# A change to a kernel

A Trainium2 kernel in Tile for eight cores. Each change is traced through the code before it is run; then its result is given, and at the end why.

## The inputs

From the reference program:

~~~python
kernel_name = 'mk_adj_resnorm_d1_adj_r2_423bc6'
~~~

The reference program's inputs, by name, type and shape, before any split over the cores:

~~~text
x: bfloat16 [16, 512, 384]
adj: bfloat16 [16, 512, 512]
L0_gnn_wq: bfloat16 [384, 384]
L0_gnn_bq: bfloat16 [384]
L0_gnn_wk: bfloat16 [384, 384]
L0_gnn_bk: bfloat16 [384]
L0_gnn_wv: bfloat16 [384, 384]
L0_gnn_bv: bfloat16 [384]
L0_gnn_wo: bfloat16 [384, 384]
L0_gnn_bo: bfloat16 [384]
L0_gnn_w1: bfloat16 [384, 1536]
L0_gnn_b1: bfloat16 [1536]
L0_gnn_w2: bfloat16 [1536, 384]
L0_gnn_b2: bfloat16 [384]
L0_gnn_alpha1: bfloat16 [384]
L0_gnn_gamma1: bfloat16 [384]
L0_gnn_alpha2: bfloat16 [384]
L0_gnn_gamma2: bfloat16 [384]
~~~

## The kernel

This version passes the check below.

~~~python
from contextlib import ExitStack
from concourse import bass, mybir
from concourse.libnrt import PhysicalAddress, get_dma_mask_from_physical, logical_to_physical_core_id
from concourse.masks import make_identity
AF = mybir.ActivationFunctionType
ALU = mybir.AluOpType
BF = mybir.dt.bfloat16
F32 = mybir.dt.float32
ET = mybir.EngineType
NB = 2
N = 512
D = 384
H = 8
DH = 48
F = 1536
KC = D // 128
FB = F // 128
TB = N // 128
EPS = 1e-6
LN_EPS = 1e-5
SCALE = DH ** -0.5
P = "L0_gnn_"
POOL_MULTS = ((0, 0, 1), (0, 1, 0), (0, 1, 2), (0, 2, 0), (0, 3, 0), (1, 0, 0), (1, 0, 2), (1, 1, 0), (1, 1, 2), (1, 2, 0))
def input_shard_spec():
    c = ("core_a", "core_b", "hbm")
    return {"x": (c, None, None), "adj": (c, None, None)}
def _phys(logical, node):
    return logical_to_physical_core_id(logical, node, trn_type="TRN2")
class Kernel:
    def __init__(self, tc, ins, out):
        self.tc, self.nc, self.ins, self.out = tc, tc.nc, ins, out
    def mm(self, name):
        return self.ps.tile([128, 512], F32, name=name, tag="mm", bufs=3)
    def mmb(self, name):
        return self.ps.tile([128, 512], BF, name=name, tag="mm", bufs=3)
    def load_inputs(self):
        nc, ins, c = self.nc, self.ins, self.const
        self.x = [c.tile([128, TB, D], BF, name=f"x{b}") for b in range(NB)]
        self.adjTa = self.att.tile([128, NB, TB, N], BF, name="adjT")
        self.adjT = [self.adjTa[:, b] for b in range(NB)]
        self.xT = [c.tile([128, KC, N], BF, name=f"xT{b}") for b in range(NB)]
        self.ident = c.tile([128, 128], BF, name="ident")
        warm = c.tile([128, N], BF, name="warm")
        nc.vector.memset(warm[:], 0.0)
        self.warm = warm
        make_identity(nc, self.ident[:])
        q = nc.sync
        def lx(b):
            q.dma_start(out=self.x[b][:], in_=ins["x"][b].rearrange("(j p) d -> p j d", p=128))
        def la(b):
            q.dma_start_transpose(out=self.adjT[b], in_=ins["adj"][b])
        def lw(name, kc, n, pool=None, **kw):
            t = (c if pool is None else pool).tile([128, kc, n], BF, name=name, **kw)
            q.dma_start(out=t[:], in_=ins[P + name].rearrange("(c p) n -> p c n", p=128))
            return t
        wq0 = lw("wq", KC, D, self.att)
        q.dma_start_transpose(out=self.xT[0][:], in_=ins["x"][0])
        wk0 = lw("wk", KC, D, self.att)
        rows = [c.tile([32, 128], BF, name=f"rows{i}") for i in range(2)]
        self.rows = rows
        for t in rows:
            nc.vector.memset(t[:], 0.0)
        a = nc.scalar
        for i, nm in enumerate(("bq", "bk")):
            a.dma_start(
                out=rows[0][4 * i:4 * i + 4, :].rearrange("r (s e) -> r s e", s=2)[:, :, 0:DH],
                in_=ins[P + nm].rearrange("(r s e) -> r s e", s=2, e=DH),
            )
        for o, nm in ((0, "b1"), (12, "alpha1"), (15, "gamma1"), (18, "bv")):
            e = o + (FB if nm == "b1" else KC)
            a.dma_start(out=rows[1][o:e, :], in_=ins[P + nm].rearrange("(r e) -> r e", e=128))
        la(0)
        self.wv = lw("wv", KC, D)
        self.wo = lw("wo", KC, D)
        bc = {}
        for nm in ("bo", "gamma2", "b2", "alpha2", "alpha1", "gamma1"):
            bc[nm] = c.tile([128, D], BF, name=nm + "_bc")
        self.bc = bc
        def lbc(*nms):
            for nm in nms:
                q.dma_start(out=bc[nm][:], in_=ins[P + nm][:].partition_broadcast(128))
        lbc("bo")
        q.dma_start_transpose(out=self.xT[1][:], in_=ins["x"][1])
        lx(0)
        la(1)
        lx(1)
        lbc("gamma2", "alpha1", "gamma1", "b2", "alpha2")
        self.w1 = lw("w1", KC, F)
        self.w2 = lw("w2", FB, D)
        scratch = self.sm.tile([128, 1], F32, name="scratch")
        nc.scalar.activation(scratch[:], warm[:, 0:1], AF.Exp)
        wp = self.mm("warm_ps")
        for _ in range(11):
            nc.tensor.matmul(wp[:], lhsT=warm[:, 0:128], rhs=warm[:], start=True, stop=True)
        self.wq = c.tile([128, KC, H, 64], BF, name="wqp")
        self.wk = c.tile([128, KC, H, 64], BF, name="wkp")
        nc.vector.memset(self.wq[:, :, :, DH:64], 0.0)
        nc.vector.memset(self.wk[:, :, :, DH:64], 0.0)
        for src, dst in ((wq0, self.wq), (wk0, self.wk)):
            nc.vector.tensor_copy(dst[:, :, :, 0:DH], src[:].rearrange("p c (h e) -> p c h e", e=DH))
        self.cols = c.tile([128, 32], F32, name="cols")
        self.bvc = c.tile([128, KC], BF, name="bvc")
        self.eps = c.tile([128, 2], F32, name="eps")
        nc.gpsimd.memset(self.eps[:, 0:1], EPS)
        nc.gpsimd.memset(self.eps[:, 1:2], LN_EPS)
        self.nhalf = c.tile([128, TB], F32, name="nhalf")
        nc.vector.memset(self.nhalf[:], -0.5)
        self.ones = c.tile([128, 1], BF, name="ones")
        nc.vector.memset(self.ones[:], 1.0)
        self.chk = [c.tile([128, 34], F32, name=f"chk{b}") for b in range(NB)]
        self.amin = [c.tile([128, 1], F32, name=f"amin{b}") for b in range(NB)]
        self.x1T = [c.tile([128, KC, N], BF, name=f"x1T{b}") for b in range(NB)]
        self.hT = [c.tile([128, FB, N], BF, name=f"hT{b}") for b in range(NB)]
        self.ctxT = [c.tile([128, KC, N], BF, name=f"ctxT{b}") for b in range(NB)]
        self.g1b2 = c.tile([128, D], BF, name="g1b2")
        self.xr = [c.tile([128, TB, D], BF, name=f"xr{b}") for b in range(NB)]
        self.u = self.xr
        self.r = [c.tile([128, TB, D], BF, name=f"r{b}") for b in range(NB)]
        self.ctxa = c.tile([128, NB, TB, D], BF, name="ctx")
        self.ctx = [self.ctxa[:, b] for b in range(NB)]
        at = self.att
        self.qTa = at.tile([128, NB, H // 2, N], BF, name="qT")
        self.kTa = at.tile([128, NB, H // 2, N], BF, name="kT")
        self.qT = [self.qTa[:, b] for b in range(NB)]
        self.kT = [self.kTa[:, b] for b in range(NB)]
        self.expA = [at.tile([128, TB, N], BF, name=f"expA{b}") for b in range(NB)]
        self.vaa = at.tile([128, NB, TB, H, DH + 1], BF, name="va")
        self.va = [self.vaa[:, b] for b in range(NB)]
        for b in range(NB):
            nc.gpsimd.memset(self.va[b][:, :, :, DH:DH + 1], 1.0)
        self.Ps, self.es, self.okm = {}, {}, []
    def columns(self, i):
        nc = self.nc
        pr = self.mmb("rows_ps")
        nc.tensor.transpose(pr[:, 0:32], self.rows[i][:], self.ident[0:32, 0:32])
        if i == 0:
            nc.vector.tensor_copy(self.cols[:, 0:8], pr[:, 0:8])
        else:
            nc.vector.tensor_copy(self.cols[:, 8:29], pr[:, 0:21])
            nc.vector.tensor_copy(self.bvc[:], pr[:, 18:21])
    def consts_cb(self):
        nc, c = self.nc, self.const
        cp = self.mm("cb_ps")
        for k in range(KC):
            nc.tensor.matmul(cp[:, 0:D], lhsT=self.bvc[:, k:k + 1].to_broadcast([128, 128]), rhs=self.wo[:, k, :], start=k == 0, stop=k == KC - 1)
        self.cb = c.tile([128, D], BF, name="cb")
        nc.vector.tensor_add(self.cb[:], cp[:, 0:D], self.bc["bo"][:])
    def consts_xr(self, b):
        for t in range(TB):
            self.nc.gpsimd.tensor_add(self.xr[b][:, t], self.x[b][:, t], self.cb[:])
    def consts_g1b2(self):
        self.nc.gpsimd.tensor_add(self.g1b2[:], self.bc["gamma1"][:], self.bc["b2"][:])
    def resid(self, b, t):
        nc = self.nc
        nc.vector.tensor_mul(self.u[b][:, t], self.r[b][:, t], self.bc["alpha1"][:])
        nc.vector.tensor_add(self.u[b][:, t], self.u[b][:, t], self.g1b2[:])
    def consts_xg(self, b):
        for t in range(TB):
            self.nc.gpsimd.tensor_add(self.x[b][:, t], self.x[b][:, t], self.bc["gamma2"][:])
    def qk(self, b, hp, which=(0, 1)):
        nc = self.nc
        for i in which:
            w, dst, col = ((self.wq, self.qT[b], 0), (self.wk, self.kT[b], 4))[i]
            p = self.mm("qk_ps")
            for c in range(KC):
                nc.tensor.matmul(p[:], lhsT=w[:, c, 2 * hp:2 * hp + 2, :].rearrange("p h e -> p (h e)"), rhs=self.xT[b][:, c, :], start=c == 0, stop=c == KC - 1)
            bias = self.cols[:, col + hp:col + hp + 1]
            if col and (b, hp) not in ((0, 2), (0, 3), (1, 0), (1, 1), (1, 2), (1, 3)):
                nc.scalar.activation(dst[:, hp, :], p[:], AF.Identity, bias=bias)
            else:
                nc.vector.tensor_scalar(out=dst[:, hp, :], in0=p[:], scalar1=bias, scalar2=1.0 if col else SCALE, op0=ALU.add, op1=ALU.mult)
    def expa(self, b, half):
        r = slice(2 * half, 2 * half + 2)
        self.nc.scalar.activation(self.expA[b][:, r, :], self.adjT[b][:, r, :], AF.Exp, accum_out=self.chk[b][:, 32 + half:33 + half])
    def v(self, b, t):
        nc = self.nc
        p = self.mm("v_ps")
        for c in range(KC):
            nc.tensor.matmul(p[:, 0:D], lhsT=self.xT[b][:, c, t * 128:(t + 1) * 128], rhs=self.wv[:, c, :], start=c == 0, stop=c == KC - 1)
        nc.vector.tensor_copy(self.va[b][:, t, :, 0:DH], p[:, 0:D].rearrange("p (h e) -> p h e", e=DH))
    def score(self, b, hp, kb):
        nc = self.nc
        s = self.ps.tile([128, 2, 512], F32, name="s", tag="s", bufs=2)
        for hh in range(2):
            r = slice(64 * hh, 64 * hh + DH)
            nc.tensor.matmul(s[:, hh, :], lhsT=self.kT[b][r, hp, kb * 128:(kb + 1) * 128], rhs=self.qT[b][r, hp, :], start=True, stop=True)
        e = self.att.tile([128, 2, N], BF, name="e", bufs=8)
        nc.scalar.activation(e[:], s[:], AF.Exp)
        self.es[b, hp, kb] = e
    def mult(self, b, hp, kb):
        nc = self.nc
        pt = self.att.tile([128, 2, N], BF, name="pt", bufs=10)
        eng = nc.gpsimd if (b, hp, kb) in POOL_MULTS else nc.vector
        eng.tensor_mul(pt[:], self.es[b, hp, kb][:], self.expA[b][:, kb:kb + 1, :].to_broadcast([128, 2, N]))
        self.Ps[b, hp, kb] = pt
    def pv(self, b, hp, hh):
        nc = self.nc
        if hh == 0:
            self.pvt = self.ps.tile([128, 2, TB, DH + 1], F32, name="pv", tag="pv", bufs=1)
        pv = self.pvt
        if True:
            for t in range(TB):
                for i, kb in enumerate((1, 2, 0, 3)):
                    nc.tensor.matmul(pv[:, hh, t, :], lhsT=self.Ps[b, hp, kb][:, hh, t * 128:(t + 1) * 128], rhs=self.va[b][:, kb, 2 * hp + hh, :], start=i == 0, stop=i == TB - 1)
    def pv_fin(self, b, hp):
        nc, pv = self.nc, self.pvt
        rz = self.chk[b][:, 8 * hp:8 * hp + 8].rearrange("p (s t) -> p s t", s=2)
        nc.vector.reciprocal(rz, pv[:, :, :, DH])
        self.last_ctx = nc.vector.tensor_mul(
            self.ctx[b][:, :, 2 * hp * DH:(2 * hp + 2) * DH].rearrange("p t (s e) -> p t s e", s=2),
            pv[:, :, :, 0:DH].rearrange("p s t e -> p t s e"),
            rz.rearrange("p s t -> p t s").unsqueeze(3).to_broadcast([128, TB, 2, DH]),
        )
    def adj_min(self, b):
        nc = self.nc
        src = self.adjT[b].rearrange("p j k -> p (j k)")
        m = self.att.tile([128, 1024], BF, name="adjm", bufs=1)
        n = 1024
        while n >= 64:
            if n == 512:
                yield
            nc.vector.tensor_tensor(out=m[:, 0:n], in0=src[:, 0:n], in1=src[:, n:2 * n], op=ALU.min)
            src = m[:]
            n //= 2
        nc.vector.tensor_reduce(out=self.amin[b][:], in_=m[:, 0:64], axis=mybir.AxisListType.X, op=ALU.min)
    def range_check(self, b):
        nc, sm = self.nc, self.sm
        hi = sm.tile([128, 1], F32, name="rzhi", bufs=2)
        lo = sm.tile([128, 1], F32, name="rzlo", bufs=2)
        t = [sm.tile([128, 1], F32, name=f"rt{i}", bufs=2) for i in range(2)]
        okm = self.const.tile([128, 1], BF, name=f"okm{b}")
        self.okm.append(okm)
        rz = self.chk[b][:]
        nc.vector.tensor_reduce(out=hi[:], in_=rz, axis=mybir.AxisListType.X, op=ALU.max)
        nc.vector.tensor_reduce(out=lo[:], in_=rz, axis=mybir.AxisListType.X, op=ALU.min)
        nc.vector.tensor_scalar(out=t[0][:], in0=hi[:], scalar1=1e13, scalar2=None, op0=ALU.is_le)
        nc.vector.scalar_tensor_tensor(out=t[1][:], in0=lo[:], scalar=1e-30, in1=t[0][:], op0=ALU.is_ge, op1=ALU.mult)
        nc.vector.scalar_tensor_tensor(out=okm[:], in0=self.amin[b][:], scalar=-32.0, in1=t[1][:], op0=ALU.is_ge, op1=ALU.mult)
    def safe_flag(self):
        nc = self.nc
        cnt = self.const.tile([1, 1], mybir.dt.int32, name="cnt")
        p = self.mm("ok_ps")
        nc.tensor.matmul(p[0:1, 0:1], lhsT=self.okm[0][:], rhs=self.okm[1][:], start=True, stop=True)
        nc.vector.tensor_copy(cnt[:], p[0:1, 0:1])
        return cnt
    def exact_attn(self):
        nc, at = self.nc, self.att
        qT = self.qTa[:].rearrange("p b g n -> p (b g n)")
        kT = self.kTa[:].rearrange("p b g n -> p (b g n)")
        va = self.vaa[:].rearrange("p b t h e -> p (b t) (h e)")
        ctx = self.ctxa[:].rearrange("p b t d -> p (b t d)")
        adj = self.adjTa[:].rearrange("p b j k -> p (b j k)")
        for b in range(NB):
            nc.sync.dma_start(out=self.adjT[b], in_=self.ins["adj"][b].rearrange("(j p) k -> p j k", p=128))
        E1 = DH + 1
        with self.tc.For_i(0, NB, 1) as b, self.tc.For_i(0, H // 2, 1) as i:
            qh = at.tile([64, 2 * N], BF, name="xq", bufs=1)
            kh = at.tile([64, 2 * N], BF, name="xk", bufs=1)
            vh = at.tile([128, TB, 2 * E1], BF, name="xv", bufs=1)
            for hh in range(2):
                r = slice(64 * hh, 64 * hh + DH)
                o = bass.ds(b * (H // 2 * N) + i * N, N)
                nc.vector.tensor_copy(qh[0:DH, hh * N:(hh + 1) * N], qT[r, o])
                nc.vector.tensor_copy(kh[0:DH, hh * N:(hh + 1) * N], kT[r, o])
            nc.vector.tensor_copy(vh[:], va[:, bass.ds(b * TB, TB), bass.ds(i * (2 * E1), 2 * E1)])
            with self.tc.For_i(0, TB, 1) as t:
                for hh in range(2):
                    s = self.mm("xs_ps")
                    nc.tensor.matmul(s[:], lhsT=qh[0:DH, bass.ds(t * 128 + hh * N, 128)], rhs=kh[0:DH, hh * N:(hh + 1) * N], start=True, stop=True)
                    sc = at.tile([128, N], F32, name="xsc", bufs=1)
                    nc.vector.tensor_add(sc[:], s[:], adj[:, bass.ds(b * (TB * N) + t * N, N)])
                    nm = self.sm.tile([128, 1], F32, name="xnm", bufs=2)
                    nc.vector.tensor_reduce(out=nm[:], in_=sc[:], axis=mybir.AxisListType.X, op=ALU.max, negate=True)
                    e = at.tile([128, N], BF, name="xe", bufs=1)
                    nc.scalar.activation(e[:], sc[:], AF.Exp, bias=nm[:, 0:1])
                    pp = self.mmb("xp_ps")
                    for kb in range(TB):
                        nc.tensor.transpose(pp[:, kb * 128:(kb + 1) * 128], e[:, kb * 128:(kb + 1) * 128], self.ident[:])
                    pT = at.tile([128, N], BF, name="xpT", bufs=1)
                    nc.vector.tensor_copy(pT[:], pp[:])
                    o = self.mm("xo_ps")
                    for kb in range(TB):
                        nc.tensor.matmul(o[:, 0:E1], lhsT=pT[:, kb * 128:(kb + 1) * 128], rhs=vh[:, kb, hh * E1:(hh + 1) * E1], start=kb == 0, stop=kb == TB - 1)
                    rz = self.sm.tile([128, 1], F32, name="xrz", bufs=2)
                    nc.vector.reciprocal(rz[:], o[:, DH:E1])
                    nc.vector.tensor_scalar_mul(ctx[:, bass.ds(b * (TB * D) + (t * D + (i * (2 * DH) + hh * DH)), DH)], o[:, 0:DH], rz[:, 0:1])
    def fallback(self, cnt, nf):
        flag = self.nc.values_load(cnt[:], min_val=0, max_val=128)
        with self.tc.If(flag < 128, preferred_fallthrough_block=False):
            self.exact_attn()
            for c in range(KC):
                self.ctxt(0, c)
            for c in range(KC - 1):
                self.ctxt(1, c)
            for h in range(2):
                for t in (2 * h, 2 * h + 1):
                    self.wo_mm(0, t)
                    self.wo_sq(0, t)
                self.wo_rs(0)
                self.wo_sc(0, h)
            self.x1t(0)
            for f in range(nf):
                self.ffn1(0, f)
    def rstd(self, ss, n, scale, eps, name):
        nc = self.nc
        v = self.sm.tile([128, TB], F32, name=name + "v", bufs=2)
        o = self.sm.tile([128, TB], F32, name=name + "o", bufs=2)
        nc.vector.tensor_scalar(out=v[:, 0:n], in0=ss, scalar1=scale, scalar2=eps, op0=ALU.mult, op1=ALU.add)
        nc.gpsimd.tensor_tensor(out=o[:, 0:n], in0=v[:, 0:n], in1=self.nhalf[:, 0:n], op=ALU.pow)
        return o
    def ctxt(self, b, c):
        nc = self.nc
        p = self.mmb("ctxT_ps")
        for t in range(TB):
            nc.tensor.transpose(p[:, t * 128:(t + 1) * 128], self.ctx[b][:, t, c * 128:(c + 1) * 128], self.ident[:])
        nc.vector.tensor_copy(self.ctxT[b][:, c, :], p[:])
    def wo_mm(self, b, t):
        nc, r, ctxT = self.nc, self.r[b], self.ctxT[b]
        p = self.mm("wo_ps")
        tok = slice(t * 128, (t + 1) * 128)
        for c in range(KC):
            nc.tensor.matmul(p[:, 0:D], lhsT=ctxT[:, c, tok], rhs=self.wo[:, c, :], start=c == 0, stop=c == KC - 1)
        nc.vector.tensor_add(r[:, t], p[:, 0:D], self.xr[b][:, t])
    def wo_sq(self, b, t):
        if t % 2 == 0:
            self.ss = self.sm.tile([128, 2], F32, name="ss", bufs=2)
        r, ss = self.r[b][:, t], self.ss[:, t % 2:t % 2 + 1]
        if (b, t) in ((0, 0), (0, 2)):
            junk = self.act.tile([128, D], BF, name="junkv", bufs=1)
            self.nc.vector.scalar_tensor_tensor(out=junk[:], in0=r, scalar=1.0, in1=r, op0=ALU.mult, op1=ALU.mult, accum_out=ss)
        else:
            junk = self.act.tile([128, D], BF, name="junk", tag="junk", bufs=1)
            self.nc.scalar.activation(junk[:], r, AF.Square, accum_out=ss)
    def wo_rs(self, b):
        self.rs = self.rstd(self.ss[:], 2, 1.0 / D, EPS, "rs1")
    def wo_sc(self, b, h):
        r = self.r[b]
        for i in range(2):
            self.nc.vector.tensor_scalar_mul(r[:, 2 * h + i], r[:, 2 * h + i], self.rs[:, i:i + 1])
    def x1t_mm(self, b):
        nc = self.nc
        self.x1p = []
        for c in range(KC):
            p = self.mmb("x1T_ps")
            for t in range(TB):
                nc.tensor.transpose(p[:, t * 128:(t + 1) * 128], self.r[b][:, t, c * 128:(c + 1) * 128], self.ident[:])
            self.x1p.append(p)
    def x1t_ev(self, b):
        for c, p in enumerate(self.x1p):
            self.nc.vector.tensor_scalar(out=self.x1T[b][:, c, :], in0=p[:], scalar1=self.cols[:, 20 + c:21 + c], scalar2=self.cols[:, 23 + c:24 + c], op0=ALU.mult, op1=ALU.add)
    def x1t(self, b):
        self.x1t_mm(b)
        self.x1t_ev(b)
    def ffn1(self, b, f):
        nc = self.nc
        p = self.mm("f1_ps")
        for c in range(KC):
            self.f1_last = nc.tensor.matmul(p[:], lhsT=self.w1[:, c, f * 128:(f + 1) * 128], rhs=self.x1T[b][:, c, :], start=c == 0, stop=c == KC - 1)
        nc.scalar.activation(self.hT[b][:, f, :], p[:], AF.Silu, bias=self.cols[:, 8 + f:9 + f])
    def ffn2(self, b, t, y):
        nc = self.nc
        hT = self.hT[b]
        junk = self.act.tile([128, D], BF, name="junk2", tag="junk", bufs=1)
        p = self.mm("f2_ps")
        tok = slice(t * 128, (t + 1) * 128)
        for f in range(FB):
            nc.tensor.matmul(p[:, 0:D], lhsT=hT[:, f, tok], rhs=self.w2[:, f, :], start=f == 0, stop=f == FB - 1)
        r2 = self.act.tile([128, D], BF, name="r2", bufs=2)
        nc.vector.tensor_add(r2[:], p[:, 0:D], self.u[b][:, t])
        ss = self.sm.tile([128, 1], F32, name="ss2", bufs=2)
        nc.scalar.activation(junk[:], r2[:], AF.Square, accum_out=ss[:])
        y0 = self.act.tile([128, D], BF, name="y0", bufs=2)
        nc.vector.tensor_mul(r2[:], r2[:], self.bc["alpha2"][:])
        rs = self.rsqrt(b, ss[:], 1.0 / D, 0, "rs2")
        nc.vector.scalar_tensor_tensor(out=y0[:], in0=r2[:], scalar=rs[:, 0:1], in1=self.x[b][:, t], op0=ALU.mult, op1=ALU.add)
        st = self.sm.tile([128, 6], F32, name="st", bufs=2)
        mv = self.sm.tile([128, 2], F32, name="mv", bufs=2)
        nc.vector.bn_stats(out=st[:], in_=y0[:])
        nc.vector.bn_aggr(out=mv[:], in_=st[:])
        rs3 = self.rsqrt(b, mv[:, 1:2], 1.0, 1, "rs3")
        nc.vector.tensor_scalar(out=y, in0=y0[:], scalar1=mv[:, 0:1], scalar2=rs3[:, 0:1], op0=ALU.subtract, op1=ALU.mult)
    def rsqrt(self, b, ss, scale, e, name):
        nc = self.nc
        if b == 0:
            return self.rstd(ss, 1, scale, (EPS, LN_EPS)[e], name)
        v = self.sm.tile([128, 1], F32, name=name + "s", bufs=2)
        o = self.sm.tile([128, 1], F32, name=name + "r", bufs=2)
        nc.scalar.activation(v[:], ss, AF.Sqrt, scale=scale, bias=self.eps[:, e:e + 1])
        nc.vector.reciprocal(o[:], v[:])
        return o
def kernel(tc, ins, outs):
    nc = tc.nc
    out = outs[0]
    pieces = [(0, 0, 2), (0, 2, 4)] + [(1, t, t + 1) for t in range(TB)]
    with (
        tc.sbuf_pool(name="const", bufs=1) as const,
        tc.sbuf_pool(name="act", bufs=1) as act,
        tc.sbuf_pool(name="sm", bufs=1) as sm,
        tc.psum_pool(name="ps", bufs=1) as ps,
        ExitStack() as stack,
    ):
        k = Kernel(tc, ins, out)
        k.const, k.act, k.sm, k.ps = const, act, sm, ps
        pid = nc.sync.partition_id()
        y = [const.tile([128, e - s, D], BF, name=f"y{i}") for i, (b, s, e) in enumerate(pieces)]
        attpool = tc.sbuf_pool(name="att", bufs=1)
        k.att = attpool.__enter__()
        k.load_inputs()
        def L(f, *args):
            return lambda: f(*args)
        def q(b, hp):
            return L(k.qk, b, hp, [0])
        def kk(b, hp):
            return L(k.qk, b, hp, [1])
        def v(b, t):
            return L(k.v, b, t)
        def pv(b, hp, hh):
            return L(k.pv, b, hp, hh)
        def fin(b, hp):
            return L(k.pv_fin, b, hp)
        def f1(b, f):
            return L(k.ffn1, b, f)
        def flag():
            k.cnt = k.safe_flag()
        amins = [k.adj_min(b) for b in range(NB)]
        def am(b):
            return L(next, amins[b], None)
        def bind(f):
            return lambda *args: L(f, *args)
        wo, wosq, wors, wosc, ctxt, x1t, xr, xg, ea, u, rc = map(bind, (
            k.wo_mm, k.wo_sq, k.wo_rs, k.wo_sc, k.ctxt, k.x1t, k.consts_xr, k.consts_xg, k.expa, k.resid, k.range_check,
        ))
        cols1, cb, g1b2 = L(k.columns, 1), k.consts_cb, k.consts_g1b2
        M = None
        def warm():
            p = k.mm("warm_ps")
            for _ in range(3):
                nc.tensor.matmul(p[:], lhsT=k.warm[:, 0:128], rhs=k.warm[:], start=True, stop=True)
        steps = [
            [ea(0, 0), ea(0, 1), v(0, 0), q(0, 2), M, kk(0, 2), M],
            [v(0, 1), v(0, 2), M, v(0, 3), M],
            [q(0, 3), M, kk(0, 3), M],
            [pv(0, 0, 0), M, pv(0, 0, 1), fin(0, 0), cols1, q(1, 0), M],
            [kk(1, 0), M, cb, q(1, 1), xr(0), M],
            [pv(0, 1, 0), M, pv(0, 1, 1), fin(0, 1), ea(1, 0), kk(1, 1), M],
            [ea(1, 1), v(1, 0), M, v(1, 1), M],
            [pv(0, 2, 0), M, pv(0, 2, 1), fin(0, 2), v(1, 2), M],
            [v(1, 3), M, pv(0, 3, 0), pv(0, 3, 1), fin(0, 3), q(1, 2), M],
            [ctxt(0, 0), ctxt(0, 1), M, ctxt(0, 2), kk(1, 2), M],
            [wo(0, 0), M, q(1, 3), wo(0, 1), M],
            [pv(1, 0, 0), wosq(0, 0), M, pv(1, 0, 1), fin(1, 0), wosq(0, 1), kk(1, 3), M, wors(0)],
            [wo(0, 2), M, wo(0, 3), wosc(0, 0), M],
            [pv(1, 1, 0), wosq(0, 2), M, pv(1, 1, 1), wosq(0, 3), fin(1, 1), wors(0), M],
            [ctxt(1, 0), M, wosc(0, 1), pv(1, 2, 0), pv(1, 2, 1), M, am(1), fin(1, 2), xr(1)],
            [L(k.x1t_mm, 0), L(k.x1t_ev, 0), ctxt(1, 1), M, f1(0, 0), M, f1(0, 1), am(1), rc(0)],
        ]
        nf = 6
        tail = [
            f1(0, 2), pv(1, 3, 0), pv(1, 3, 1), fin(1, 3), rc(1), f1(0, 3), g1b2, f1(0, 4), flag, f1(0, 5), L(lambda: k.fallback(k.cnt, nf)),
            ctxt(1, 2), f1(0, 6), xg(0),
            wo(1, 0), wosq(1, 0), wo(1, 1), wosq(1, 1), f1(0, 7), wors(1), wo(1, 2), wo(1, 3), wosc(1, 0), wosq(1, 2), wosq(1, 3), f1(0, 8), wors(1), u(0, 0),
            f1(0, 9), wosc(1, 1), u(0, 1), f1(0, 10), x1t(1), f1(0, 11), u(0, 2), u(0, 3), xg(1),
        ]
        with tc.manual_schedule(engines={ET.PE, ET.DVE, ET.Activation, ET.Pool}):
            k.columns(0)
            k.qk(0, 0)
            k.qk(0, 1)
            am(0)()
            am(0)()
            for i, w in enumerate(steps):
                b, hp, kb = i // 8, i // 2 % 4, i % 2 * 2
                k.score(b, hp, kb)
                k.score(b, hp, kb + 1)
                for step in w:
                    if step is M:
                        k.mult(b, hp, kb)
                        kb += 1
                    else:
                        step()
            for step in tail:
                step()
        for t in range(TB):
            k.resid(1, t)
        attpool.__exit__(None, None, None)
        rxpool = stack.enter_context(tc.sbuf_pool(name="rxp", bufs=1))
        rx = [rxpool.tile([128, 7, e - s, D], BF, name=f"rx{i}") for i, (b, s, e) in enumerate(pieces)]
        with tc.collective(replica_groups=[list(range(8))], shared_outs=[t[:] for t in rx], sems=len(pieces)) as cc:
            def send(i, first=False):
                for arm in tc.SwitchCoreId([ET.Pool], n=256):
                    r = arm.logical % 8
                    base = arm.logical - r
                    if r == 0:
                        if first:
                            cc.wait_entry_barrier(synchronizes=[t[:] for t in rx])
                        continue
                    dp = _phys(base, arm.node_id_4)
                    pa = PhysicalAddress.from_phys(dp)
                    mask = get_dma_mask_from_physical(arm.pa.phys, dp)
                    cc.remote_dma(rx[i][:, r - 1], y[i][:], remote_sem=cc.sems[i], pid=pa.pnc, routing_id=pa.rid, dma_engine_mask=mask)
            for i in range(2):
                k.ffn2(0, 2 * i, y[i][:, 0])
                k.ffn2(0, 2 * i + 1, y[i][:, 1])
                send(i, first=i == 0)
            for f in range(FB):
                k.ffn1(1, f)
            for t in range(TB):
                k.ffn2(1, t, y[2 + t][:, 0])
                send(2 + t)
            for arm in tc.SwitchCoreId([ET.Pool], n=256):
                if arm.logical % 8:
                    continue
                inc = sum(
                    get_dma_mask_from_physical(_phys(arm.logical + s, arm.node_id_4), arm.pa.phys).bit_count()
                    for s in range(1, 8)
                )
                for i in range(len(pieces)):
                    cc.wait_inc(cc.sems[i], inc, acquire=[rx[i][:]])
        o4 = out.rearrange("(r b) (j p) d -> b p r j d", b=NB, p=128)
        for kk in tc.Switch({ET.SP: pid}, n=8):
            if kk:
                continue
            for i, (b, s, e) in enumerate(pieces):
                for j in range(s, e):
                    nc.sync.dma_start(out=o4[b, :, 0, j], in_=y[i][:, j - s])
                    nc.sync.dma_start(out=o4[b, :, 1:8, j], in_=rx[i][:, :, j - s])
~~~

## The check

Each version is built for the chip and then run in the instruction-level simulator with its race detector on. The run must end, and the outputs must be finite and agree with the reference within bounds. A version can fail by a data race, a semaphore race, a deadlock, NaN or inf, wrong values, a read of memory that it has not written, or a refusal by the build. The simulator fills memory that was never written with NaN and refuses most reads of bytes that still belong to an earlier tile. Tile gives a tile its slot at its first write; tiles of one tag take their slots in the order in which the code first writes them, while other ready work may be reordered; a deadlock over slots is found when the kernel is built.

## Change 1, to the kernel above

~~~diff
--- before.py
+++ after.py
@@ -107,7 +107,8 @@
         nc.vector.memset(self.nhalf[:], -0.5)
         self.ones = c.tile([128, 1], BF, name="ones")
         nc.vector.memset(self.ones[:], 1.0)
-        self.chk = [c.tile([128, 34], F32, name=f"chk{b}") for b in range(NB)]
+        self.chka = c.tile([128, NB, 34], F32, name="chk")
+        self.chk = [self.chka[:, b] for b in range(NB)]
         self.amin = [c.tile([128, 1], F32, name=f"amin{b}") for b in range(NB)]
         self.x1T = [c.tile([128, KC, N], BF, name=f"x1T{b}") for b in range(NB)]
         self.hT = [c.tile([128, FB, N], BF, name=f"hT{b}") for b in range(NB)]
@@ -128,7 +129,7 @@
         self.va = [self.vaa[:, b] for b in range(NB)]
         for b in range(NB):
             nc.gpsimd.memset(self.va[b][:, :, :, DH:DH + 1], 1.0)
-        self.Ps, self.es, self.okm = {}, {}, []
+        self.Ps, self.es = {}, {}
     def columns(self, i):
         nc = self.nc
         pr = self.mmb("rows_ps")
@@ -217,30 +218,35 @@
         m = self.att.tile([128, 1024], BF, name="adjm", bufs=1)
         n = 1024
         while n >= 64:
-            if n == 512:
+            if n == 128:
                 yield
-            nc.vector.tensor_tensor(out=m[:, 0:n], in0=src[:, 0:n], in1=src[:, n:2 * n], op=ALU.min)
+            eng = nc.gpsimd if b and n > 128 else nc.vector
+            eng.tensor_tensor(out=m[:, 0:n], in0=src[:, 0:n], in1=src[:, n:2 * n], op=ALU.min)
             src = m[:]
             n //= 2
         nc.vector.tensor_reduce(out=self.amin[b][:], in_=m[:, 0:64], axis=mybir.AxisListType.X, op=ALU.min)
-    def range_check(self, b):
+    def bias_check(self):
+        nc = self.nc
+        self.bok = self.const.tile([128, 1], F32, name="bok")
+        m = self.sm.tile([128, 1], F32, name="bmin")
+        nc.vector.tensor_tensor(out=m[:], in0=self.amin[0][:], in1=self.amin[1][:], op=ALU.min)
+        nc.vector.tensor_scalar(out=self.bok[:], in0=m[:], scalar1=-32.0, scalar2=None, op0=ALU.is_ge)
+    def range_check(self):
         nc, sm = self.nc, self.sm
-        hi = sm.tile([128, 1], F32, name="rzhi", bufs=2)
-        lo = sm.tile([128, 1], F32, name="rzlo", bufs=2)
-        t = [sm.tile([128, 1], F32, name=f"rt{i}", bufs=2) for i in range(2)]
-        okm = self.const.tile([128, 1], BF, name=f"okm{b}")
-        self.okm.append(okm)
-        rz = self.chk[b][:]
+        hi = sm.tile([128, 1], F32, name="rzhi")
+        lo = sm.tile([128, 1], F32, name="rzlo")
+        t = sm.tile([128, 1], F32, name="rt")
+        self.okm = self.const.tile([128, 1], BF, name="okm")
+        rz = self.chka[:].rearrange("p b n -> p (b n)")
         nc.vector.tensor_reduce(out=hi[:], in_=rz, axis=mybir.AxisListType.X, op=ALU.max)
         nc.vector.tensor_reduce(out=lo[:], in_=rz, axis=mybir.AxisListType.X, op=ALU.min)
-        nc.vector.tensor_scalar(out=t[0][:], in0=hi[:], scalar1=1e13, scalar2=None, op0=ALU.is_le)
-        nc.vector.scalar_tensor_tensor(out=t[1][:], in0=lo[:], scalar=1e-30, in1=t[0][:], op0=ALU.is_ge, op1=ALU.mult)
-        nc.vector.scalar_tensor_tensor(out=okm[:], in0=self.amin[b][:], scalar=-32.0, in1=t[1][:], op0=ALU.is_ge, op1=ALU.mult)
+        nc.vector.scalar_tensor_tensor(out=t[:], in0=hi[:], scalar=1e13, in1=self.bok[:], op0=ALU.is_le, op1=ALU.mult)
+        nc.vector.scalar_tensor_tensor(out=self.okm[:], in0=lo[:], scalar=1e-30, in1=t[:], op0=ALU.is_ge, op1=ALU.mult)
     def safe_flag(self):
         nc = self.nc
         cnt = self.const.tile([1, 1], mybir.dt.int32, name="cnt")
         p = self.mm("ok_ps")
-        nc.tensor.matmul(p[0:1, 0:1], lhsT=self.okm[0][:], rhs=self.okm[1][:], start=True, stop=True)
+        nc.tensor.matmul(p[0:1, 0:1], lhsT=self.okm[:], rhs=self.ones[:], start=True, stop=True)
         nc.vector.tensor_copy(cnt[:], p[0:1, 0:1])
         return cnt
     def exact_attn(self):
@@ -427,11 +433,12 @@
             return L(next, amins[b], None)
         def bind(f):
             return lambda *args: L(f, *args)
-        wo, wosq, wors, wosc, ctxt, x1t, xr, xg, ea, u, rc = map(bind, (
-            k.wo_mm, k.wo_sq, k.wo_rs, k.wo_sc, k.ctxt, k.x1t, k.consts_xr, k.consts_xg, k.expa, k.resid, k.range_check,
+        wo, wosq, wors, wosc, ctxt, x1t, xr, xg, ea, u = map(bind, (
+            k.wo_mm, k.wo_sq, k.wo_rs, k.wo_sc, k.ctxt, k.x1t, k.consts_xr, k.consts_xg, k.expa, k.resid,
         ))
         cols1, cb, g1b2 = L(k.columns, 1), k.consts_cb, k.consts_g1b2
         M = None
+        M14 = L(k.mult, 1, 3, 1)
         def warm():
             p = k.mm("warm_ps")
             for _ in range(3):
@@ -451,15 +458,15 @@
             [pv(1, 0, 0), wosq(0, 0), M, pv(1, 0, 1), fin(1, 0), wosq(0, 1), kk(1, 3), M, wors(0)],
             [wo(0, 2), M, wo(0, 3), wosc(0, 0), M],
             [pv(1, 1, 0), wosq(0, 2), M, pv(1, 1, 1), wosq(0, 3), fin(1, 1), wors(0), M],
-            [ctxt(1, 0), M, wosc(0, 1), pv(1, 2, 0), pv(1, 2, 1), M, am(1), fin(1, 2), xr(1)],
-            [L(k.x1t_mm, 0), L(k.x1t_ev, 0), ctxt(1, 1), M, f1(0, 0), M, f1(0, 1), am(1), rc(0)],
+            [ctxt(1, 0), M, pv(1, 2, 0), pv(1, 2, 1), wosc(0, 1), fin(1, 2), xr(1), am(1)],
+            [L(k.x1t_mm, 0), L(k.x1t_ev, 0), M14, M, f1(0, 0), M, f1(0, 1), am(1), k.bias_check],
         ]
-        nf = 6
+        nf = 7
         tail = [
-            f1(0, 2), pv(1, 3, 0), pv(1, 3, 1), fin(1, 3), rc(1), f1(0, 3), g1b2, f1(0, 4), flag, f1(0, 5), L(lambda: k.fallback(k.cnt, nf)),
-            ctxt(1, 2), f1(0, 6), xg(0),
-            wo(1, 0), wosq(1, 0), wo(1, 1), wosq(1, 1), f1(0, 7), wors(1), wo(1, 2), wo(1, 3), wosc(1, 0), wosq(1, 2), wosq(1, 3), f1(0, 8), wors(1), u(0, 0),
-            f1(0, 9), wosc(1, 1), u(0, 1), f1(0, 10), x1t(1), f1(0, 11), u(0, 2), u(0, 3), xg(1),
+            f1(0, 2), pv(1, 3, 0), pv(1, 3, 1), ctxt(1, 1), fin(1, 3), k.range_check, f1(0, 3), g1b2, f1(0, 4), f1(0, 5), flag, f1(0, 6), L(lambda: k.fallback(k.cnt, nf)),
+            ctxt(1, 2), f1(0, 7), xg(0),
+            wo(1, 0), wosq(1, 0), wo(1, 1), wosq(1, 1), f1(0, 8), wors(1), wo(1, 2), wo(1, 3), wosc(1, 0), wosq(1, 2), wosq(1, 3), f1(0, 9), wors(1), u(0, 0),
+            f1(0, 10), wosc(1, 1), u(0, 1), f1(0, 11), x1t(1), u(0, 2), u(0, 3), xg(1),
         ]
         with tc.manual_schedule(engines={ET.PE, ET.DVE, ET.Activation, ET.Pool}):
             k.columns(0)
~~~

### Trace

1. The hunks, in order.
 - `chk` becomes one tile `chka` [128, 2, 34] F32 with per-batch views.
 - The `okm` list is dropped from `load_inputs`.
 - `adj_min` yields at `n == 128` instead of 512, and for b = 1 runs n > 128 on Pool.
 - `bias_check` is new; it writes `bok` and `bmin`.
 - `range_check` runs once over 68 columns and writes a single `okm`; `safe_flag` multiplies it with `ones`.
 - `rc` leaves the map and `M14` is defined.
 - Steps 14 and 15 are reordered.
 - `nf` goes to 7, and the tail moves `ctxt(1, 1)`, `flag` and the f1 calls.

2. Is every column of `chka` written before `rz = self.chka[:].rearrange("p b n -> p (b n)")` is reduced? Per batch, `pv_fin` writes `8 * hp:8 * hp + 8` for hp 0..3, which is columns 0..31. `expa` writes columns 32 and 33 through `accum_out`. `fin(0, 0..3)` sit in steps 3, 5, 7 and 8; `fin(1, 0..2)` in steps 11, 13 and 14; `fin(1, 3)` in the tail directly before `k.range_check`. `ea(0, 0)` and `ea(0, 1)` are in step 0, `ea(1, 0)` in step 5, `ea(1, 1)` in step 6. All 68 columns are written before the read. The view `self.chka[:, b]` is an access pattern that is sliced again, as `self.qT[b]` is, and the rearrange merges contiguous dimensions 2 and 34. The order of `fin(1, 3)` and `k.range_check` in the tail settles this.

3. `adj_min` by hand for b = 1. The first `next` runs n = 1024: Pool writes m[0:1024] from src[0:1024] and src[1024:2048], the full 4 x 512 row. At n = 512, Pool writes m[0:512] from m[0:512] and m[512:1024]; at n = 256 it does the same with 256. At n = 128 the generator yields. The second `next` runs n = 128 on DVE, then n = 64, then the reduce over m[0:64] into `amin[1]`. The generator ends there, and the `None` default of `next` absorbs the end. For b = 0 both halves run through `am(0)()` twice, all on DVE. Each batch gets exactly two calls: step 14 and step 15 hold the two for b = 1. `amin[1]` is therefore complete when `k.bias_check` follows the second `am(1)`.

4. Are the Pool operands legal and ordered? `adjT` and `adjm` are in SBUF, bf16, starting at partition 0; the skill's ban on Pool access concerns PSUM. The kernel already issues `nc.gpsimd.tensor_tensor` with `ALU.pow`; `ALU.min` uses the same two-input elementwise form. At n = 512 and 256 the output exactly overlaps the first input element for element, and the second input lies outside the output range. The GPSIMD page warns that consecutive Pool instructions are no barrier between Q7 cores, but here the Pool folds depend on one another through tile `m`, which Tile synchronizes, and nothing moves across partitions. Pool to DVE at n = 128 is a dependency on tile `m` that Tile synchronizes. `adjm` has bufs=1, and the b = 1 tile is first written after the b = 0 reduce, long before in program order. No hazard remains in the split.

5. Does the mult count still fit? Step 14 has b = 1, hp = 3, kb = 0 and a single M, giving `mult(1, 3, 0)`. Step 15 starts with kb = 2; `M14` calls `k.mult(1, 3, 1)` and the two Ms give kb 2 and 3. All four `Ps[1, 3, *]` exist before `pv(1, 3, 0)` in the tail. `es[1, 3, 1]` was made by the `score` at the start of step 14.

6. Slot rotation after the shift. `pt` has 10 slots: the tile of (1, 3, 1) is number 29 and takes the slot of 19 = (1, 0, 3), read by `pv(1, 0, *)` in step 11. Number 31 takes that of 22 = (1, 1, 2), read in step 13. `e` has 8 slots: numbers 24 to 29 hold at most six of them, and the mult of 22 = (1, 1, 2) was in step 11, with 23 also consumed there, so two are left for 30 and 31. Delaying the mult of number 29 holds its own slot only until step 15, and number 37 does not exist. No wait turns back on itself.

7. PSUM. `pv` has one slot: `pv(1, 2, *)` then `fin(1, 2)` in step 14, then `pv(1, 3, *)` in the tail. `pv(1, 2)` needs mults (1, 2, 0..3), made in steps 12 and 13. `mm` has three slots: `x1t_mm` takes all three, and `x1t_ev` follows before the next `mm` tile. In the tail, `ctxt(1, 1)` takes one after `f1(0, 2)` and is evacuated by DVE ahead of `fin(1, 3)`; nothing earlier on DVE needs a later PE product. The new final order `f1(0, 11), x1t(1)` needs three slots, freed by Silu on ACT.

8. Does `ctxt(1, 1)` before `fin(1, 3)` read unwritten ctx? c = 1 covers columns 128..255. Pairs span 96 columns: hp 1 covers 96..191 and hp 2 covers 192..287. Both `fin(1, 1)` and `fin(1, 2)` precede it. `ctxt(1, 2)`, which needs hp 3, remains after the fallback.

9. `wosc(0, 1)` in step 14 uses `self.rs` from the last `wors(0)` in step 13, and no other `wors` intervenes. It precedes `x1t_mm` in step 15, so r[0] tiles 2 and 3 are scaled before the transposes. `xr(1)` still precedes both the b = 1 `wo` calls and `xg(1)`.

10. The flag. `bok` is 1.0 where min(amin0, amin1) >= -32, the conjunction of the two former tests. `t` is (hi <= 1e13) * bok, and `okm` is (lo >= 1e-30) * t. The extremes over 68 columns equal the conjunction over two batches. The matmul of `okm` [128, 1] bf16 with `ones` [128, 1] bf16 sums to 128 when all rows pass; `ones` is memset in `load_inputs`. The comparison `flag < 128` keeps its meaning.

11. The fallback set. Before it, f1(0, 0) to f1(0, 6) are done, and `range(nf)` with 7 redoes 0..6. It redoes ctxt(1, 0) and ctxt(1, 1), both issued earlier. `u(0, 0)`, which overwrites xr[0], comes after. f1 7..11 follow, so each hT block is present once. Nothing stale survives on the taken branch.

12. Names and space: `rc` and `okm[0]` have no remaining reader. The sm tiles go from eight small ones to four; const keeps about the same bytes. All new DVE operands are SBUF, partition 0, so no two inputs differ in quadrant.

13. Weighing: no fault was met. The riskiest new access is DVE reading `adjm` after Pool's three folds, closed by the shared tile `m` and by `am(1)` running in steps 14 and 15 ahead of `k.bias_check`. The 68-column read is closed by `fin(1, 3)` before `k.range_check`. The remaining doubt is a builder rule on Pool `min`, which no printed line shows. The forecast is a pass.

Verdict before the run: it passes the check (chance of passing: 90 in 100).

### Result

The version was refused by the build.

~~~text
AssertionError: tensor_tensor on nc.gpsimd: min with in0 dt.bfloat16, in1 dt.bfloat16 and out dt.bfloat16 has no Pool-engine datapath: with a floating-point out the Pool engine runs only pow, or add, subtract and mult on floating-point inputs (neuron-cc: NCC_IBIR766 "the Pool engine only supports pow/add/subtract/mult for float TensorTensor", or NCC_IXCG966 / NCC_IXCG083 when in0 is a 32- or 64-bit integer); use nc.vector.tensor_tensor
~~~

## Trying a fix

The message refuses an nc.gpsimd tensor_tensor with min, two bf16 inputs and a bf16 output: for tensor_tensor Pool has only pow, add, subtract and mult for floating-point inputs and output. The line `eng = nc.gpsimd if b and n > 128 else nc.vector`, added by the change, sends three folds of b = 1 there, n = 1024, 512 and 256, with `op=ALU.min` between adjT and `adjm`, all BF. Step 4 inferred legality from the `ALU.pow` call, but that does not cover min. Step 13 only doubted it. The repair must supply an engine that has the minimum: the message names nc.vector.tensor_tensor, which b = 0 already uses. Only this engine choice goes; the yield at 128, the joint checks and the schedule stay. The other Pool tensor_tensor calls are adds, multiplications and pow.

~~~diff
--- before.py
+++ after.py
@@ -221,6 +221,5 @@
             if n == 128:
                 yield
-            eng = nc.gpsimd if b and n > 128 else nc.vector
-            eng.tensor_tensor(out=m[:, 0:n], in0=src[:, 0:n], in1=src[:, n:2 * n], op=ALU.min)
+            nc.vector.tensor_tensor(out=m[:, 0:n], in0=src[:, 0:n], in1=src[:, n:2 * n], op=ALU.min)
             src = m[:]
             n //= 2
~~~

All five folds and the final reduce of each batch now run on DVE, so no Pool min remains. The same values reach `amin`, and `fin(1, 2)` and `xr(1)` stand before the first `am(1)`. The extra DVE folds take no new slot or byte. What may still be hidden is a fault in the moved `ctxt(1, 1)`, the 68-column reduce or the seven-block fallback; their orders hold in the code, so a pass is likely. Chance of passing: 92 in 100.

The patched version passed the check.

The run confirms that, with every minimum on `nc.vector`, the version builds and passes; it was not run on a chip. That bears out both halves of the trial: the cause and the reading that the moved steps hide no second fault. The patch cures the fault. It gives up the Pool share of the b = 1 folds and keeps the rest of the change. The yield could also return to 512, which the run did not test.

## Why change 1 failed

The deciding rule goes by operation and dtype, and it comes from the build's own message: a Pool `tensor_tensor` with a floating-point output accepts a short list of operations, and a minimum is not on it. Before the change, the loop in `adj_min` named `nc.vector` outright for both batches. That fixed choice of engine kept every fold off Pool.

On a chip. The build refuses this version, so no program exists and nothing reaches a chip.

The trace in hindsight. Step 4 went wrong. It cited the existing `nc.gpsimd.tensor_tensor` with `ALU.pow` and held that "`ALU.min` uses the same two-input elementwise form". That made legality a matter of the instruction's shape. It was assumed, not checked, that Pool accepts any ALU operation in `tensor_tensor`.

The printed code gave a hint. Every floating-point `tensor_tensor` form on Pool in the first kernel is `tensor_add`, `tensor_mul` or the `pow` in `rstd`, and all `ALU.min` work stood on `nc.vector`. This does not prove the rule, but it showed that `min` on Pool was new and that no line supported it. Step 13 did name "a builder rule on Pool `min`" as the remaining doubt, yet it ranked the `adjm` handover between Pool and DVE as the riskiest access.

The recounts that decide the rest hold in steps 2, 5, 6, 8 and 11, and so does the count of two `next` calls per batch in step 3. The patched version keeps those orders and passed.

To carry over. When a change puts a `tensor_tensor` with a floating-point output on `nc.gpsimd`, check the ALU operation itself against what Pool runs (by this message pow, or add, subtract and mult on floating-point inputs). Another operation already running there does not make `min` legal.
